# A change to a kernel

A Trainium2 kernel in Tile for eight cores. Each change is traced through the code before it is run; then its result is given, and at the end why.

## The inputs

The reference program's inputs, by name, type and shape, before any split over the cores:

~~~text
x: bfloat16 [8, 512, 32, 32]
L0_conv_norm_w: bfloat16 [512]
L0_conv_norm_b: bfloat16 [512]
L0_conv_qkv_w: bfloat16 [1536, 512]
L0_conv_qkv_b: bfloat16 [1536]
L0_conv_proj_w: bfloat16 [512, 512]
L0_conv_proj_b: bfloat16 [512]
L1_conv_gn_gamma: bfloat16 [512]
L1_conv_gn_beta: bfloat16 [512]
L1_conv_wq: bfloat16 [512, 512]
L1_conv_bq: bfloat16 [512]
L1_conv_wk: bfloat16 [512, 512]
L1_conv_bk: bfloat16 [512]
L1_conv_wv: bfloat16 [512, 512]
L1_conv_bv: bfloat16 [512]
L1_conv_wo: bfloat16 [512, 512]
L1_conv_bo: bfloat16 [512]
~~~

## The kernel

This version passes the check below.

~~~python
import math
from concourse import mybir
from concourse.libnrt import PhysicalAddress, get_dma_mask_from_physical, logical_to_physical_core_id
AF = mybir.ActivationFunctionType
ALU = mybir.AluOpType
BF = mybir.dt.bfloat16
F32 = mybir.dt.float32
AX = mybir.AxisListType
C = 512
N = 1024
CT = 4
NH = 8
HD = 64
MT = N // 128
def input_shard_spec():
    return {"x": (("core_a", "core_b", "hbm"), None, None, None)}
def _select(nc, t, ncol, base, step, mult, op, fill):
    nc.gpsimd.affine_select(
        out=t, in_=t, compare_op=op, fill=fill, base=base, pattern=[[step, ncol]], channel_multiplier=mult
    )
def kernel(tc, ins, outs):
    nc = tc.nc
    out = outs[0]
    x_d = ins["x"][0].rearrange("(t p) h w -> p t (h w)", p=128)
    outv = out.rearrange("b (t p) h w -> b p t (h w)", p=128)
    mm = nc.tensor.matmul
    V, A, G, S = nc.vector, nc.scalar, nc.gpsimd, nc.sync
    keep = tc.sbuf_pool(name="keep", bufs=1)
    psum = tc.psum_pool(name="psum", bufs=1)
    with keep as kp, psum as pp:
        def ring(dt=F32, shape=(128, 2, 512)):
            return pp.tile(list(shape), dt, name="r", tag="r", bufs=3)
        def small():
            return pp.tile([128, 16], F32, name="oS", tag=("oA", "oB")[next(tog) % 2], bufs=1)
        tog = iter(range(100000))
        x = kp.tile([128, CT, N], BF, name="x")
        y = kp.tile([128, CT, N], BF, name="y")
        kk = kp.tile([128, CT, N], BF, name="kk")
        vv = kp.tile([128, MT, C], BF, name="vv")
        yz = kp.tile([128, CT, N], BF, name="yz")
        AT = kp.tile([128, CT, C], BF, name="AT")
        WovT = kp.tile([128, CT, C], BF, name="WovT")
        wpT = kp.tile([128, CT, C], BF, name="wpT")
        vnames = [
            ("L0_conv_norm_w", 4), ("L0_conv_norm_b", 4), ("L0_conv_qkv_b", 12), ("L0_conv_proj_b", 4),
            ("L1_conv_gn_gamma", 4), ("L1_conv_gn_beta", 4), ("L1_conv_bq", 4), ("L1_conv_bv", 4), ("L1_conv_bo", 4),
        ]
        nv = sum(n for _, n in vnames)
        vraw = kp.tile([nv, 128], BF, name="vraw")
        vec = kp.tile([128, nv], BF, name="vec")
        vecf = kp.tile([128, nv], F32, name="vecf")
        ident = kp.tile([128, 128], BF, name="ident")
        grp = kp.tile([128, 128], F32, name="grp")
        ones = kp.tile([128, 128], BF, name="ones")
        onesf = kp.tile([128, 128], F32, name="onesf")
        def sm(name, shape, dt=F32):
            return kp.tile([128] + list(shape), dt, name=name)
        LO, HI = 1e-20, 1e20
        rcs = kp.tile([128, 72], F32, name="rcs")
        flags = kp.tile([1, 8, 8], F32, name="flags")
        anybad = kp.tile([1, 1], mybir.dt.int32, name="anybad")
        offs = {}
        o = 0
        for nm, n in vnames:
            offs[nm] = o
            o += n
        def col(nm, t, n=1, f=True):
            return (vecf if f else vec)[:, offs[nm] + t:offs[nm] + t + n]
        with tc.sbuf_pool(name="l0", bufs=1) as lp, tc.manual_schedule(engines={mybir.EngineType.PE}):
            h = lp.tile([128, CT, N], BF, name="h")
            q = lp.tile([128, CT, N], BF, name="q")
            k = lp.tile([128, CT, N], BF, name="k")
            va = lp.tile([128, MT, NH, HD + 1], BF, name="va")
            wT = lp.tile([128, CT, 3 * C], BF, name="wT")
            wk = lp.tile([128, CT, C], BF, name="wk")
            wq = lp.tile([128, CT, C], BF, name="wq")
            wv = lp.tile([128, CT, C], BF, name="wv")
            woT = lp.tile([128, CT, C], BF, name="woT")
            wqT = lp.tile([128, CT, C], BF, name="wqT")
            wvT = lp.tile([128, CT, C], BF, name="wvT")
            wk_d = ins["L1_conv_wk"].rearrange("(t p) c -> p t c", p=128)
            wq_d = ins["L1_conv_wq"].rearrange("(t p) c -> p t c", p=128)
            for t in range(CT):
                (S, A)[t % 2].dma_start(out=x[:, t, :], in_=x_d[:, t, :])
            for nm, n in vnames:
                G.dma_start(out=vraw[offs[nm]:offs[nm] + n, :], in_=ins[nm].rearrange("(t p) -> t p", p=128))
            S.dma_start(out=wk[:, 0:2, :], in_=wk_d[:, 0:2, :])
            A.dma_start(out=wq[:, 0:2, :], in_=wq_d[:, 0:2, :])
            S.dma_start(out=wk[:, 2:4, :], in_=wk_d[:, 2:4, :])
            A.dma_start(out=wq[:, 2:4, :], in_=wq_d[:, 2:4, :])
            wqkv = ins["L0_conv_qkv_w"]
            for lo, hi in ((0, 2 * C), (2 * C, 3 * C)):
                for t in range(CT):
                    S.dma_start_transpose(out=wT[:, t, lo:hi], in_=wqkv[lo:hi, t * 128:(t + 1) * 128])
            S.dma_start(out=wv[:], in_=ins["L1_conv_wv"].rearrange("(t p) c -> p t c", p=128))
            for nm, dst in (("L1_conv_wo", woT), ("L0_conv_proj_w", wpT), ("L1_conv_wq", wqT), ("L1_conv_wv", wvT)):
                for t in range(CT):
                    S.dma_start_transpose(out=dst[:, t, :], in_=ins[nm][:, t * 128:(t + 1) * 128])
            G.memset(ident[:], 1.0)
            _select(nc, ident[:], 128, 0, -1, 1, ALU.is_equal, 0.0)
            G.memset(grp[:], 1.0 / 16.0)
            for g in range(8):
                sl = grp[:, g * 16:(g + 1) * 16]
                _select(nc, sl, 16, -16 * g, 0, 1, ALU.is_ge, 0.0)
                _select(nc, sl, 16, 16 * g + 15, 0, -1, ALU.is_ge, 0.0)
            G.memset(ones[:], 1.0)
            G.memset(onesf[:], 1.0)
            G.memset(va[:, :, :, HD:HD + 1], 1.0)
            mhalf = kp.tile([128, 8], F32, name="mhalf")
            G.memset(mhalf[:], -0.5)
            st2 = sm("st2", [CT, 2])
            for t in (0, 2, 3):
                bs = lp.tile([128, 2, 6], F32, name="bs", bufs=4)
                for j in range(2):
                    V.bn_stats(bs[:, j, :], x[:, t, j * 512:(j + 1) * 512])
                ag = lp.tile([128, 2], F32, name="ag", bufs=4)
                V.bn_aggr(ag[:], bs[:].rearrange("p a b -> p (a b)"))
                V.tensor_copy(st2[:, t, 0:1], ag[:, 0:1])
                V.scalar_tensor_tensor(st2[:, t, 1:2], ag[:, 0:1], ag[:, 0:1], ag[:, 1:2], ALU.mult, ALU.add)
            jx = lp.tile([128, N], BF, name="jx", bufs=2)
            A.activation(jx[:], x[:, 1, :], AF.Copy, scale=1.0 / N, accum_out=st2[:, 1, 0:1])
            jx = lp.tile([128, N], BF, name="jx", bufs=2)
            A.activation(jx[:], x[:, 1, :], AF.Square, scale=1.0 / math.sqrt(N), accum_out=st2[:, 1, 1:2])
            psa = [ring(), ring()]
            def a_mm(ot):
                for ct in range(CT):
                    mm(psa[ct // 2][:, ct % 2, :], lhsT=wk[:, ot, ct * 128:(ct + 1) * 128], rhs=wq[:, ot, :], start=ot == 0, stop=ot == CT - 1)
            a_mm(0)
            pg = pp.tile([128, 16], F32, name="pg", tag="oB", bufs=1)
            mm(pg[:, 0:8], lhsT=grp[:], rhs=st2[:].rearrange("p a b -> p (a b)"), start=True, stop=True)
            a_mm(1)
            pt = pp.tile([128, nv], BF, name="pt", tag="oA", bufs=1)
            nc.tensor.transpose(pt[:], vraw[:], ident[0:nv, 0:nv])
            a_mm(2)
            a_mm(3)
            gm = sm("gm", [CT, 2])
            V.tensor_copy(gm[:].rearrange("p a b -> p (a b)"), pg[:, 0:8])
            var = sm("var", [CT])
            V.scalar_tensor_tensor(var[:], gm[:, :, 0], -1.0, gm[:, :, 0], ALU.mult, ALU.mult)
            V.tensor_tensor(var[:], gm[:, :, 1], var[:], ALU.add)
            V.tensor_scalar(var[:], var[:], 0.0, 1e-5, ALU.max, ALU.add)
            V.tensor_copy(vecf[:], pt[:])
            V.tensor_copy(vec[:], vecf[:])
            rs = sm("rs", [CT])
            G.tensor_tensor(rs[:], var[:], mhalf[:, 0:CT], ALU.pow)
            sc = sm("sc", [CT])
            sh = sm("sh", [CT])
            V.tensor_tensor(sc[:], rs[:], col("L0_conv_norm_w", 0, 4), ALU.mult)
            V.tensor_tensor(sh[:], gm[:, :, 0], sc[:], ALU.mult)
            V.tensor_tensor(sh[:], col("L0_conv_norm_b", 0, 4), sh[:], ALU.subtract)
            for t in range(CT):
                V.tensor_scalar(h[:, t, :], x[:, t, :], sc[:, t:t + 1], sh[:, t:t + 1], ALU.mult, ALU.add)
            for ct in range(CT):
                A.activation(AT[:, ct, :], psa[ct // 2][:, ct % 2, :], AF.Copy, scale=col("L1_conv_gn_gamma", ct))
            def u_qk(is_k, t, ch):
                def f(ps):
                    base = C if is_k else 0
                    for c in range(CT):
                        mm(ps, lhsT=wT[:, c, base + t * 128:base + (t + 1) * 128], rhs=h[:, c, ch * 512:(ch + 1) * 512], start=c == 0, stop=c == CT - 1)
                    yield
                    if is_k:
                        V.tensor_copy(k[:, t, ch * 512:(ch + 1) * 512], ps)
                    else:
                        V.tensor_scalar(q[:, t, ch * 512:(ch + 1) * 512], ps, col("L0_conv_qkv_b", t), None, ALU.add)
                return f
            def u_v(m):
                def f(ps):
                    for c in range(CT):
                        mm(ps, lhsT=h[:, c, m * 128:(m + 1) * 128], rhs=wT[:, c, 2 * C:3 * C], start=c == 0, stop=c == CT - 1)
                    yield
                    V.tensor_copy(va[:, m, :, 0:HD], ps.rearrange("p (a b) -> p a b", b=HD))
                return f
            def u_wov(ct):
                def f(ps):
                    for ot in range(CT):
                        mm(ps, lhsT=wv[:, ot, ct * 128:(ct + 1) * 128], rhs=woT[:, ot, :], start=ot == 0, stop=ot == CT - 1)
                    yield
                    V.tensor_scalar(WovT[:, ct, :], ps, col("L1_conv_gn_gamma", ct), None, ALU.mult)
                return f
            def run(*units):
                ps = ring()
                gens = [u(ps[:, i, :]) for i, u in enumerate(units)]
                for _ in range(2):
                    for g in gens:
                        next(g, None)
            gb = sm("gb", [CT, 2], BF)
            eq = sm("eq", [CT, 2], BF)
            ev = sm("ev", [CT, 2], BF)
            wu = sm("wu", [CT, 2], BF)
            zz = sm("zz", [CT, 2])
            pbm = sm("pbm", [CT])
            m0 = sm("m0", [1])
            msum = sm("msum", [1])
            def vec_a():
                V.tensor_reduce(msum[:], gm[:, :, 0], AX.X, ALU.add)
                ps = ring()
                mm(ps[:, 0, 0:1], lhsT=onesf[:], rhs=msum[:], start=True, stop=True)
                V.tensor_scalar(m0[:], ps[:, 0, 0:1], 1.0 / C, None, ALU.mult)
                for ct in range(CT):
                    for c in range(CT):
                        mm(ps[:, 1, ct:ct + 1], lhsT=wpT[:, c, ct * 128:(ct + 1) * 128], rhs=col("L0_conv_qkv_b", 8 + c, 1, False), start=(ct == 0 and c == 0), stop=c == CT - 1, skip_group_check=True)
                V.tensor_tensor(pbm[:], ps[:, 1, 0:4], col("L0_conv_proj_b", 0, 4), ALU.add)
                V.tensor_scalar(pbm[:], pbm[:], m0[:], None, ALU.subtract)
            def vec_b():
                V.tensor_copy(gb[:, :, 0], col("L1_conv_gn_gamma", 0, 4, False))
                V.tensor_copy(gb[:, :, 1], col("L1_conv_gn_beta", 0, 4, False))
                ps = ring()
                for i, (dst, wt_, bn) in enumerate(((eq, wqT, "L1_conv_bq"), (ev, wvT, "L1_conv_bv"))):
                    for ot in range(CT):
                        for c in range(CT):
                            mm(ps[:, i, ot * 2:ot * 2 + 2], lhsT=wt_[:, c, ot * 128:(ot + 1) * 128], rhs=gb[:, c, :], start=(c == 0 and ot == 0), stop=c == CT - 1, skip_group_check=True)
                    V.tensor_copy(dst[:, :, 0], ps[:, i, 0:8:2])
                    V.tensor_tensor(dst[:, :, 1], ps[:, i, 1:8:2], col(bn, 0, 4), ALU.add)
            def vec_c():
                ps = ring()
                for i, (wt_, e) in enumerate(((wk, eq), (woT, ev))):
                    for ct in range(CT):
                        for ot in range(CT):
                            mm(ps[:, i, ct * 2:ct * 2 + 2], lhsT=wt_[:, ot, ct * 128:(ct + 1) * 128], rhs=e[:, ot, :], start=(ct == 0 and ot == 0), stop=ot == CT - 1, skip_group_check=True)
                V.tensor_tensor(wu[:], ps[:, 0, 0:8].rearrange("p (a b) -> p a b", b=2), col("L1_conv_gn_gamma", 0, 4).unsqueeze(2).to_broadcast([128, CT, 2]), ALU.mult)
                V.tensor_copy(zz[:].rearrange("p a b -> p (a b)"), ps[:, 1, 0:8])
            on = {}
            oT = {}
            acc = {}
            def qk2(half, p, g):
                pes = []
                ss = [ring(), ring()]
                for i in range(2):
                    m = 2 * g + i
                    for hh in range(2):
                        r = slice(hh * 64, hh * 64 + 64)
                        mm(ss[i][:, hh, :], lhsT=k[r, p, m * 128:(m + 1) * 128], rhs=q[r, p, half * 512:(half + 1) * 512], start=True, stop=True)
                for i in range(2):
                    pe = lp.tile([128, 2, 512], BF, name="pe", bufs=6)
                    A.activation(pe[:], ss[i][:], AF.Exp, scale=1.0 / math.sqrt(HD))
                    pes.append(pe)
                return pes
            def pv2(half, p, g, pes):
                if g == 0:
                    acc[0] = pp.tile([128, 4, HD + 1], F32, name="oA", tag="oA", bufs=1)
                    acc[1] = pp.tile([128, 4, HD + 1], F32, name="oB", tag="oB", bufs=1)
                for i in range(2):
                    m = 2 * g + i
                    for hh in range(2):
                        for nt in range(4):
                            mm(acc[hh][:, nt, :], lhsT=pes[i][:, hh, nt * 128:(nt + 1) * 128], rhs=va[:, m, 2 * p + hh, :],
                               start=(m == 0 and nt == 0), stop=m == MT - 1, skip_group_check=True)
                if g == 3:
                    for hh in range(2):
                        i = ((half * 4 + p) * 2 + hh) * 4
                        rc = rcs[:, i:i + 4]
                        V.reciprocal(rc, acc[hh][:, :, HD])
                        V.tensor_tensor(
                            on[half][:, :, (2 * p + hh) * HD:(2 * p + hh + 1) * HD], acc[hh][:, :, 0:HD],
                            rc.unsqueeze(2).to_broadcast([128, 4, HD]), ALU.mult)
            def otr(half, ps_):
                pt = ring(BF, (128, 2, 1024))
                for i, p in enumerate(ps_):
                    for nt in range(4):
                        nc.tensor.transpose(pt[:, i, nt * 128:(nt + 1) * 128], on[half][:, nt, p * 128:(p + 1) * 128], ident[:])
                for i, p in enumerate(ps_):
                    V.tensor_copy(oT[half][:, p, :], pt[:, i, 0:512])
            ysum = sm("ysum", [8])
            ysq = sm("ysq", [8])
            def u_po(half, t):
                def f(ps):
                    for c in range(CT):
                        mm(ps, lhsT=wpT[:, c, t * 128:(t + 1) * 128], rhs=oT[half][:, c, :], start=c == 0, stop=c == CT - 1)
                    yield
                    sl = slice(half * 512, (half + 1) * 512)
                    i = half * 4 + t
                    V.scalar_tensor_tensor(y[:, t, sl], ps, pbm[:, t:t + 1], x[:, t, sl], ALU.add, ALU.add, accum_out=ysum[:, i:i + 1])
                    jk = lp.tile([128, 512], BF, name="jk", bufs=2)
                    A.activation(jk[:], y[:, t, sl], AF.Square, accum_out=ysq[:, i:i + 1])
                return f
            def u_lk(half, t, act=False):
                def f(ps):
                    sl = slice(half * 512, (half + 1) * 512)
                    for c in range(CT):
                        mm(ps, lhsT=AT[:, c, t * 128:(t + 1) * 128], rhs=y[:, c, sl], start=c == 0, stop=c == CT - 1)
                    yield
                    if act:
                        A.activation(kk[:, t, sl], ps, AF.Copy, scale=col("L1_conv_gn_gamma", t))
                    else:
                        V.tensor_scalar(kk[:, t, sl], ps, col("L1_conv_gn_gamma", t), None, ALU.mult)
                return f
            def u_lv(jt):
                def f(ps):
                    for c in range(CT):
                        mm(ps, lhsT=y[:, c, jt * 128:(jt + 1) * 128], rhs=WovT[:, c, :], start=c == 0, stop=c == CT - 1)
                    yield
                    A.copy(vv[:, jt, :], ps)
                return f
            def U(*units):
                return lambda: run(*units)
            run(u_qk(True, 0, 0), u_qk(False, 0, 0))
            run(u_v(0), u_v(1))
            fill = {
                (0, 0, 0): [U(u_qk(True, 0, 1), u_v(2))],
                (0, 0, 1): [U(u_v(3), u_v(4))],
                (0, 0, 2): [U(u_v(5), u_qk(True, 1, 0))],
                (0, 0, 3): [U(u_v(6), u_v(7)), U(u_qk(False, 1, 0))],
                (0, 1, 0): [U(u_qk(True, 1, 1))],
                (0, 1, 1): [U(u_qk(True, 2, 0))],
                (0, 1, 2): [U(u_qk(False, 2, 0))],
                (0, 1, 3): [U(u_qk(True, 2, 1))],
                (0, 2, 0): [U(u_qk(True, 3, 0))],
                (0, 2, 1): [U(u_qk(False, 3, 0))],
                (0, 2, 2): [U(u_qk(True, 3, 1))],
                (0, 2, 3): [U(u_qk(False, 0, 1))],
                (0, 3, 0): [U(u_wov(0))],
                (0, 3, 1): [vec_a],
                (0, 3, 2): [U(u_wov(1))],
                (0, 3, 3): [U(u_qk(False, 1, 1))],
                (1, 0, 0): [U(u_wov(2))],
                (1, 0, 1): [lambda: otr(0, [0, 1])],
                (1, 0, 2): [lambda: otr(0, [2, 3])],
                (1, 0, 3): [U(u_po(0, 0))],
                (1, 1, 0): [U(u_qk(False, 2, 1))],
                (1, 1, 1): [U(u_po(0, 1))],
                (1, 1, 2): [U(u_po(0, 2))],
                (1, 1, 3): [U(u_qk(False, 3, 1))],
                (1, 2, 0): [U(u_po(0, 3))],
                (1, 2, 1): [U(u_wov(3))],
                (1, 2, 2): [vec_b],
                (1, 2, 3): [U(u_lk(0, 0))],
                (1, 3, 0): [vec_c],
                (1, 3, 1): [lambda: otr(1, [0, 1])],
                (1, 3, 2): [U(u_lk(0, 1))],
            }
            seq = [(hf, p, g) for hf in range(2) for p in range(4) for g in range(4)]
            prev = None
            for hf in range(2):
                on[hf] = lp.tile([128, 4, C], BF, name="on", bufs=2)
                oT[hf] = lp.tile([128, CT, 512], BF, name="oT", bufs=2)
            for st in seq:
                pes = qk2(*st)
                if prev is not None:
                    pv2(*prev[0], prev[1])
                for f in fill.get(st, []):
                    f()
                prev = (st, pes)
            run(u_lk(0, 2), u_lk(0, 3))
            pv2(*prev[0], prev[1])
            run(u_lv(0), u_lv(1))
            otr(1, [2, 3])
            run(u_lv(2), u_lv(3))
            run(u_po(1, 0), u_po(1, 1))
            run(u_po(1, 2), u_po(1, 3))
            run(u_lk(1, 0), u_lk(1, 1, True))
            run(u_lk(1, 2), u_lk(1, 3, True))
            s2 = sm("s2", [2])
            V.tensor_reduce(s2[:, 0:1], ysum[:], AX.X, ALU.add)
            V.tensor_reduce(s2[:, 1:2], ysq[:], AX.X, ALU.add)
            ps = small()
            mm(ps[:, 0:2], lhsT=onesf[:], rhs=s2[:], start=True, stop=True)
            tot = sm("tot", [2])
            V.tensor_scalar(tot[:], ps[:, 0:2], 1.0 / (C * N), None, ALU.mult)
            v1 = sm("v1", [1])
            V.tensor_tensor(v1[:], tot[:, 0:1], tot[:, 0:1], ALU.mult)
            V.tensor_tensor(v1[:], tot[:, 1:2], v1[:], ALU.subtract)
            V.tensor_scalar(v1[:], v1[:], 0.0, 1e-5, ALU.max, ALU.add)
            rstd = sm("rstd", [1])
            G.tensor_tensor(rstd[:], v1[:], mhalf[:, 0:1], ALU.pow)
            rsc = sm("rsc", [1])
            V.tensor_scalar(rsc[:], rstd[:], 1.0 / math.sqrt(C), None, ALU.mult)
            esc = sm("esc", [1])
            V.tensor_tensor(esc[:], rstd[:], rsc[:], ALU.mult)
            nmr = sm("nmr", [1])
            V.tensor_scalar(nmr[:], tot[:, 0:1], rstd[:], -1.0, ALU.mult, ALU.mult)
            ps = small()
            for jt in range(MT):
                for c in range(CT):
                    mm(ps[:, jt * 2:jt * 2 + 2], lhsT=y[:, c, jt * 128:(jt + 1) * 128], rhs=wu[:, c, :], start=(jt == 0 and c == 0), stop=c == CT - 1, skip_group_check=True)
            kd = sm("kd", [16])
            V.tensor_copy(kd[:], ps[:])
            kb = sm("kb", [MT])
            V.scalar_tensor_tensor(kb[:], kd[:, 0:16:2], nmr[:], kd[:, 1:16:2], ALU.mult, ALU.add)
            V.tensor_scalar(kb[:], kb[:], rsc[:], None, ALU.mult)
            zc = sm("zc", [CT])
            V.scalar_tensor_tensor(zc[:], zz[:, :, 0], nmr[:], zz[:, :, 1], ALU.mult, ALU.add)
            V.scalar_tensor_tensor(zc[:], zc[:], m0[:], col("L1_conv_bo", 0, 4), ALU.add, ALU.add)
            for t in range(CT):
                V.tensor_scalar(yz[:, t, :], y[:, t, :], zc[:, t:t + 1], None, ALU.add)
        WS = [256, 256, 256, 256]
        GR = [2, 2, 2, 1]
        P, SP = mybir.EngineType.Pool, mybir.EngineType.SP
        with tc.sbuf_pool(name="l1", bufs=1, reuse_waits="tile") as lp, tc.manual_schedule(engines={mybir.EngineType.PE}):
            pieces = []
            i0 = 0
            for ch, W in enumerate(WS):
                for t0 in range(0, CT, GR[ch]):
                    pieces.append((ch, i0, W, t0, GR[ch]))
                i0 += W
            res = [lp.tile([128, g, W], BF, name=f"res{i}") for i, (ch, i0, W, t0, g) in enumerate(pieces)]
            every = [lp.tile([128, 8, g * W], BF, name=f"every{i}") for i, (ch, i0, W, t0, g) in enumerate(pieces)]
            rank0 = [list(range(8))]
            p1 = {}
            pa = {}
            R = {}
            def qk(ch, gs=(0, 1, 2, 3)):
                W = WS[ch]
                isl = slice(sum(WS[:ch]), sum(WS[:ch]) + W)
                if 0 in gs:
                    p1[ch] = lp.tile([128, MT, W], BF, name="p1", bufs=3)
                    pa[ch] = lp.tile([128, W], F32, name="pa", bufs=3)
                for g in gs:
                    s = ring()
                    for i in range(2):
                        jt = 2 * g + i
                        for c in range(CT):
                            mm(s[:, i, 0:W], lhsT=kk[:, c, jt * 128:(jt + 1) * 128], rhs=y[:, c, isl], start=c == 0, stop=c == CT - 1)
                    for i in range(2):
                        jt = 2 * g + i
                        A.activation(p1[ch][:, jt, :], s[:, i, 0:W], AF.Exp, scale=esc[:], bias=kb[:, jt:jt + 1])
                        if jt == 1:
                            V.tensor_tensor(pa[ch][:], p1[ch][:, 0, :], p1[ch][:, 1, :], ALU.add)
                        elif jt > 1:
                            V.tensor_tensor(pa[ch][:], pa[ch][:], p1[ch][:, jt, :], ALU.add)
            def denom(ch):
                W = WS[ch]
                accb = lp.tile([128, W], BF, name="accb", bufs=2)
                V.tensor_copy(accb[:], pa[ch][:])
                R[ch] = lp.tile([128, W], F32, name="R", bufs=2)
                ps = pp.tile([128, 16], F32, name="oS", tag="oA", bufs=1)
                for it in range(W // 128):
                    mm(ps[:, it:it + 1], lhsT=accb[:, it * 128:(it + 1) * 128], rhs=ones[:, 0:1], start=it == 0, stop=True, skip_group_check=True)
                rc = lp.tile([128, 4], F32, name="rc1", bufs=2)
                ro = 64 + sum(WS[:ch]) // 128
                V.reciprocal(rcs[:, ro:ro + W // 128], ps[:, 0:W // 128])
                V.tensor_scalar(rc[:, 0:W // 128], rcs[:, ro:ro + W // 128], rstd[:], None, ALU.mult)
                dg = lp.tile([128, 4, 128], BF, name="dg", bufs=2)
                for it in range(W // 128):
                    V.tensor_scalar(dg[:, it, :], ident[:], rc[:, it:it + 1], None, ALU.mult)
                return dg
            def bcast(ch, dg):
                W = WS[ch]
                psr = pp.tile([128, 512], F32, name="oR", tag="oB", bufs=1)
                mm(psr[:, 0:W], lhsT=ones[:], rhs=dg[:].rearrange("p a b -> p (a b)")[:, 0:W], start=True, stop=True)
                A.copy(R[ch][:], psr[:, 0:W])
            def pv(ch, ts):
                W = WS[ch]
                i0 = sum(WS[:ch])
                ps = ring()
                for i, t in enumerate(ts):
                    for jt in range(MT):
                        mm(ps[:, i, 0:W], lhsT=vv[:, jt, t * 128:(t + 1) * 128], rhs=p1[ch][:, jt, :], start=jt == 0, stop=jt == MT - 1)
                return ps
            def fin(ch, ps, ts):
                W = WS[ch]
                i0 = sum(WS[:ch])
                for i, t in enumerate(ts):
                    tm = lp.tile([128, W], BF, name="tm", bufs=4)
                    V.tensor_tensor(tm[:], ps[:, i, 0:W], R[ch][:], ALU.mult)
                    j = next(n for n, pc in enumerate(pieces) if pc[0] == ch and pc[3] <= t < pc[3] + pc[4])
                    V.tensor_tensor(res[j][:, t - pieces[j][3], :], tm[:], yz[:, t, i0:i0 + W], ALU.add)
            with tc.collective(replica_groups=rank0, shared_outs=[e[:] for e in every] + [flags[:]], sems=len(pieces) + 1) as cc:
                def send(j):
                    ch, i0, W, t0, g = pieces[j]
                    for arm in tc.SwitchCoreId([P, SP], n=128):
                        rank = arm.logical % 8
                        if rank:
                            dst = PhysicalAddress.from_phys(logical_to_physical_core_id(arm.logical - rank, arm.node_id_4, trn_type="TRN2"))
                            mask = get_dma_mask_from_physical(arm.pa.phys, dst.phys)
                            engs = [e for e in range(16) if mask >> e & 1][-8:]
                            cc.remote_dma(every[j][:, rank, :], res[j][:].rearrange("p a b -> p (a b)"), remote_sem=cc.sems[j], pid=dst.pnc, routing_id=dst.rid, dma_engine_mask=sum(1 << e for e in engs))
                        else:
                            if j == 0:
                                cc.wait_entry_barrier(synchronizes=[e[:] for e in every])
                            S.dma_start(out=outv[0][:, t0:t0 + g, i0:i0 + W], in_=res[j][:])
                            cc.wait_inc(cc.sems[j], 56, acquire=[every[j][:]])
                            for t in range(g):
                                S.dma_start(
                                    out=outs[0][1:8].rearrange("b (t p) h w -> p b t (h w)", p=128)[:, :, t0 + t, i0:i0 + W],
                                    in_=every[j][:, 1:8, t * W:(t + 1) * W])
                def emit(ch, halves=(0, 1)):
                    if 0 in halves:
                        dg = denom(ch)
                    for hv in halves:
                        ts = [2 * hv, 2 * hv + 1]
                        ps = pv(ch, ts)
                        if hv == 0:
                            bcast(ch, dg)
                        fin(ch, ps, ts)
                        for j, pc in enumerate(pieces):
                            if pc[0] == ch and pc[3] in ts:
                                send(j)
                qk(0)
                run(u_lv(4), u_lv(5))
                run(u_lv(6), u_lv(7))
                emit(0)
                qk(1)
                qk(2, (0, 1))
                emit(1)
                qk(2, (2, 3))
                qk(3, (0, 1))
                emit(2, (0,))
                qk(3, (2, 3))
                emit(2, (1,))
                emit(3)
                ck = lp.tile([128, 72], F32, name="ck")
                V.tensor_scalar(ck[:], rcs[:], LO, HI, ALU.max, ALU.min)
                V.tensor_tensor(ck[:], ck[:], rcs[:], ALU.is_equal)
                good = lp.tile([128, 1], F32, name="good")
                V.tensor_reduce(good[:], ck[:], AX.X, ALU.min)
                ps = pp.tile([128, 16], F32, name="oS", tag="oA", bufs=1)
                mm(ps[0:1, 0:1], lhsT=good[:], rhs=onesf[:, 0:1], start=True, stop=True)
                bad = lp.tile([1, 8], F32, name="bad")
                V.tensor_scalar(bad[:], ps[0:1, 0:1].to_broadcast([1, 8]), 127.5, None, ALU.is_lt)
                cc.remote_dma_broadcast_einops(flags[:], bad[:], remote_sem=cc.sems[len(pieces)], repeat="R p f -> S p R f")
                cc.wait_inc(cc.sems[len(pieces)], 16, acquire=[flags[:]])
                fsum = lp.tile([1, 1], F32, name="fsum")
                V.tensor_reduce(fsum[:], flags[:].rearrange("p a b -> p (a b)"), AX.X, ALU.add)
                V.tensor_copy(anybad[:], fsum[:])
        with tc.If(nc.values_load(anybad[0:1, 0:1], min_val=0, max_val=64) > 0):
            with tc.sbuf_pool(name="sp", bufs=1) as lp:
                def load_t(src):
                    raw = lp.tile([128, CT, C], BF, name="raw", bufs=2)
                    S.dma_start(out=raw[:], in_=src.rearrange("(t p) c -> p t c", p=128))
                    w = lp.tile([128, CT, C], BF, name="w", bufs=2)
                    for t in range(CT):
                        ps = ring(BF, (128, 2, 1024))
                        for ot in range(CT):
                            nc.tensor.transpose(ps[:, 0, ot * 128:(ot + 1) * 128], raw[:, ot, t * 128:(t + 1) * 128], ident[:])
                        V.tensor_copy(w[:, t, :], ps[:, 0, 0:512])
                    return w
                def linear(w, src, evac):
                    for t in range(CT):
                        for ch in range(2):
                            ps = ring()
                            for c in range(CT):
                                mm(ps[:, 0, :], lhsT=w[:, c, t * 128:(t + 1) * 128], rhs=src[:, c, ch * 512:(ch + 1) * 512], start=c == 0, stop=c == CT - 1)
                            evac(t, slice(ch * 512, (ch + 1) * 512), ps[:, 0, :])
                def values(w, src, dst):
                    for m in range(MT):
                        ps = ring()
                        for c in range(CT):
                            mm(ps[:, 0, :], lhsT=src[:, c, m * 128:(m + 1) * 128], rhs=w[:, c, :], start=c == 0, stop=c == CT - 1)
                        V.tensor_copy(dst[:, m, :], ps[:, 0, :])
                def probs(terms, scale):
                    s = ring()
                    for ch in range(2):
                        for i, (l, r) in enumerate(terms):
                            mm(s[:, ch, :], lhsT=l, rhs=r[:, ch * 512:(ch + 1) * 512], start=i == 0, stop=i == len(terms) - 1)
                    mx = lp.tile([128, 1], F32, name="mx", bufs=2)
                    V.tensor_reduce(mx[:], s[:].rearrange("p a b -> p (a b)"), AX.X, ALU.max)
                    V.tensor_scalar(mx[:], mx[:], -scale, None, ALU.mult)
                    P_ = lp.tile([128, N], BF, name="P", bufs=2)
                    sm_ = lp.tile([128, 1], F32, name="sm_", bufs=2)
                    A.activation(P_[:], s[:].rearrange("p a b -> p (a b)"), AF.Exp, bias=mx[:], scale=scale, accum_out=sm_[:])
                    V.reciprocal(sm_[:], sm_[:])
                    V.tensor_scalar(P_[:], P_[:], sm_[:], None, ALU.mult)
                    ps = ring(BF, (128, 2, 1024))
                    for m in range(MT):
                        nc.tensor.transpose(ps[:, 0, m * 128:(m + 1) * 128], P_[:, m * 128:(m + 1) * 128], ident[:])
                    PT = lp.tile([128, MT, 128], BF, name="PT", bufs=2)
                    V.tensor_copy(PT[:].rearrange("p a b -> p (a b)"), ps[:, 0, :])
                    return PT
                qs = lp.tile([128, CT, N], BF, name="qs")
                ks = lp.tile([128, CT, N], BF, name="ks")
                hs = lp.tile([128, CT, N], BF, name="hs")
                vs = lp.tile([128, MT, C], BF, name="vs")
                ons = lp.tile([128, MT, C], BF, name="ons")
                os_ = lp.tile([128, CT, N], BF, name="os_")
                for t in range(CT):
                    V.tensor_scalar(hs[:, t, :], x[:, t, :], sc[:, t:t + 1], sh[:, t:t + 1], ALU.mult, ALU.add)
                wqkv = ins["L0_conv_qkv_w"]
                linear(load_t(wqkv[0:C, :]), hs, lambda t, sl, ps: V.tensor_scalar(qs[:, t, sl], ps, col("L0_conv_qkv_b", t), None, ALU.add))
                linear(load_t(wqkv[C:2 * C, :]), hs, lambda t, sl, ps: V.tensor_copy(ks[:, t, sl], ps))
                values(load_t(wqkv[2 * C:3 * C, :]), hs, vs)
                for hd in range(NH):
                    r = slice(hd % 2 * HD, hd % 2 * HD + HD)
                    for nt in range(MT):
                        PT = probs([(qs[r, hd // 2, nt * 128:(nt + 1) * 128], ks[r, hd // 2, :])], 1.0 / math.sqrt(HD))
                        ps = ring()
                        for m in range(MT):
                            mm(ps[:, 0, 0:HD], lhsT=PT[:, m, :], rhs=vs[:, m, hd * HD:(hd + 1) * HD], start=m == 0, stop=m == MT - 1)
                        V.tensor_copy(ons[:, nt, hd * HD:(hd + 1) * HD], ps[:, 0, 0:HD])
                for t in range(CT):
                    ps = ring(BF, (128, 2, 1024))
                    for nt in range(MT):
                        nc.tensor.transpose(ps[:, 0, nt * 128:(nt + 1) * 128], ons[:, nt, t * 128:(t + 1) * 128], ident[:])
                    V.tensor_copy(os_[:, t, :], ps[:, 0, :])
                s8 = lp.tile([128, 2, 8], F32, name="s8")
                def evac_y(t, sl, ps):
                    i = t * 2 + sl.start // 512
                    V.scalar_tensor_tensor(y[:, t, sl], ps, pbm[:, t:t + 1], x[:, t, sl], ALU.add, ALU.add, accum_out=s8[:, 0, i:i + 1])
                    jk = lp.tile([128, 512], BF, name="jk", bufs=2)
                    A.activation(jk[:], y[:, t, sl], AF.Square, accum_out=s8[:, 1, i:i + 1])
                linear(load_t(ins["L0_conv_proj_w"]), os_, evac_y)
                s2 = lp.tile([128, 2], F32, name="s2")
                V.tensor_reduce(s2[:], s8[:], AX.X, ALU.add)
                ps = ring()
                mm(ps[:, 0, 0:2], lhsT=onesf[:], rhs=s2[:], start=True, stop=True)
                tot = lp.tile([128, 2], F32, name="tot")
                V.tensor_scalar(tot[:], ps[:, 0, 0:2], 1.0 / (C * N), None, ALU.mult)
                v1 = lp.tile([128, 1], F32, name="v1")
                V.tensor_tensor(v1[:], tot[:, 0:1], tot[:, 0:1], ALU.mult)
                V.tensor_tensor(v1[:], tot[:, 1:2], v1[:], ALU.subtract)
                V.tensor_scalar(v1[:], v1[:], 0.0, 1e-5, ALU.max, ALU.add)
                G.tensor_tensor(v1[:], v1[:], mhalf[:, 0:1], ALU.pow)
                s1 = lp.tile([128, 2, CT], F32, name="s1")
                V.tensor_scalar(s1[:, 0, :], col("L1_conv_gn_gamma", 0, 4), v1[:], None, ALU.mult)
                V.tensor_scalar(s1[:, 1, :], s1[:, 0, :], tot[:, 0:1], None, ALU.mult)
                V.tensor_tensor(s1[:, 1, :], col("L1_conv_gn_beta", 0, 4), s1[:, 1, :], ALU.subtract)
                for t in range(CT):
                    V.tensor_scalar(hs[:, t, :], y[:, t, :], s1[:, 0, t:t + 1], s1[:, 1, t:t + 1], ALU.mult, ALU.add)
                linear(load_t(ins["L1_conv_wq"]), hs, lambda t, sl, ps: V.tensor_scalar(qs[:, t, sl], ps, col("L1_conv_bq", t), None, ALU.add))
                linear(load_t(ins["L1_conv_wk"]), hs, lambda t, sl, ps: V.tensor_copy(ks[:, t, sl], ps))
                values(load_t(ins["L1_conv_wv"]), hs, vs)
                for nt in range(MT):
                    sl = slice(nt * 128, (nt + 1) * 128)
                    PT = probs([(qs[:, c, sl], ks[:, c, :]) for c in range(CT)], 1.0 / math.sqrt(C))
                    for t in range(CT):
                        ps = ring()
                        for m in range(MT):
                            mm(ps[:, 0, 0:128], lhsT=vs[:, m, t * 128:(t + 1) * 128], rhs=PT[:, m, :], start=m == 0, stop=m == MT - 1)
                        V.tensor_scalar(os_[:, t, sl], ps[:, 0, 0:128], col("L1_conv_bv", t), None, ALU.add)
                rb = lp.tile([128, CT], F32, name="rb")
                V.tensor_scalar(rb[:], col("L1_conv_bo", 0, 4), m0[:], None, ALU.add)
                linear(load_t(ins["L1_conv_wo"]), os_, lambda t, sl, ps: V.scalar_tensor_tensor(hs[:, t, sl], ps, rb[:, t:t + 1], y[:, t, sl], ALU.add, ALU.add))
                for i in range(4):
                    mine = lp.tile([128, CT, 256], BF, name="mine", bufs=1)
                    V.tensor_copy(mine[:], hs[:, :, i * 256:(i + 1) * 256])
                    ev = lp.tile([128, 8, CT * 256], BF, name="ev", bufs=1)
                    with tc.collective(replica_groups=rank0, shared_outs=[ev[:]], sems=1) as c2:
                        c2.remote_dma_broadcast_einops(ev[:], mine[:].rearrange("p a b -> p (a b)"), remote_sem=c2.sems[0], repeat="R p f -> S p R f")
                        c2.wait_inc(c2.sems[0], 16, acquire=[ev[:]])
                    for b in range(8):
                        S.dma_start(out=outv[b][:, :, i * 256:(i + 1) * 256], in_=ev[:, b].rearrange("p (t w) -> p t w", t=CT))
~~~

## The check

Each version is built for the chip and then run in the instruction-level simulator with its race detector on. The run must end, and the outputs must be finite and agree with the reference within bounds. A version can fail by a data race, a semaphore race, a deadlock, NaN or inf, wrong values, a read of memory that it has not written, or a refusal by the build. The simulator fills memory that was never written with NaN and refuses most reads of bytes that still belong to an earlier tile. Tile gives a tile its slot at its first write; tiles of one tag take their slots in the order in which the code first writes them, while other ready work may be reordered; a deadlock over slots is found when the kernel is built.

## Change 1, to the kernel above

~~~diff
--- before.py
+++ after.py
@@ -1,5 +1,6 @@
 import math
 from concourse import mybir
+from concourse import bass
 from concourse.libnrt import PhysicalAddress, get_dma_mask_from_physical, logical_to_physical_core_id
 AF = mybir.ActivationFunctionType
 ALU = mybir.AluOpType
@@ -121,6 +122,11 @@
             A.activation(jx[:], x[:, 1, :], AF.Copy, scale=1.0 / N, accum_out=st2[:, 1, 0:1])
             jx = lp.tile([128, N], BF, name="jx", bufs=2)
             A.activation(jx[:], x[:, 1, :], AF.Square, scale=1.0 / math.sqrt(N), accum_out=st2[:, 1, 1:2])
+            wz = lp.tile([128, 512], BF, name="wz")
+            V.memset(wz[:], 0.0)
+            wps = pp.tile([128, 512], F32, name="wps", tag="oA", bufs=1)
+            for _ in range(12):
+                mm(wps[:], lhsT=wz[:, 0:128], rhs=wz[:], start=True, stop=True)
             psa = [ring(), ring()]
             def a_mm(ot):
                 for ct in range(CT):
@@ -152,23 +158,31 @@
                 V.tensor_scalar(h[:, t, :], x[:, t, :], sc[:, t:t + 1], sh[:, t:t + 1], ALU.mult, ALU.add)
             for ct in range(CT):
                 A.activation(AT[:, ct, :], psa[ct // 2][:, ct % 2, :], AF.Copy, scale=col("L1_conv_gn_gamma", ct))
-            def u_qk(is_k, t, ch):
+            def u_qk(is_k, t, ch, act=False):
                 def f(ps):
                     base = C if is_k else 0
                     for c in range(CT):
                         mm(ps, lhsT=wT[:, c, base + t * 128:base + (t + 1) * 128], rhs=h[:, c, ch * 512:(ch + 1) * 512], start=c == 0, stop=c == CT - 1)
                     yield
-                    if is_k:
-                        V.tensor_copy(k[:, t, ch * 512:(ch + 1) * 512], ps)
+                    sl = slice(ch * 512, (ch + 1) * 512)
+                    if is_k and act:
+                        A.copy(k[:, t, sl], ps)
+                    elif is_k:
+                        V.tensor_copy(k[:, t, sl], ps)
+                    elif act:
+                        A.activation(q[:, t, sl], ps, AF.Identity, bias=col("L0_conv_qkv_b", t))
                     else:
-                        V.tensor_scalar(q[:, t, ch * 512:(ch + 1) * 512], ps, col("L0_conv_qkv_b", t), None, ALU.add)
+                        V.tensor_scalar(q[:, t, sl], ps, col("L0_conv_qkv_b", t), None, ALU.add)
                 return f
-            def u_v(m):
+            def u_v(m, act=False):
                 def f(ps):
                     for c in range(CT):
                         mm(ps, lhsT=h[:, c, m * 128:(m + 1) * 128], rhs=wT[:, c, 2 * C:3 * C], start=c == 0, stop=c == CT - 1)
                     yield
-                    V.tensor_copy(va[:, m, :, 0:HD], ps.rearrange("p (a b) -> p a b", b=HD))
+                    if act:
+                        A.copy(va[:, m, :, 0:HD], ps.rearrange("p (a b) -> p a b", b=HD))
+                    else:
+                        V.tensor_copy(va[:, m, :, 0:HD], ps.rearrange("p (a b) -> p a b", b=HD))
                 return f
             def u_wov(ct):
                 def f(ps):
@@ -284,23 +298,31 @@
                     else:
                         V.tensor_scalar(kk[:, t, sl], ps, col("L1_conv_gn_gamma", t), None, ALU.mult)
                 return f
-            def u_lv(jt):
+            def u_lv(jt, act=False):
                 def f(ps):
                     for c in range(CT):
                         mm(ps, lhsT=y[:, c, jt * 128:(jt + 1) * 128], rhs=WovT[:, c, :], start=c == 0, stop=c == CT - 1)
                     yield
-                    A.copy(vv[:, jt, :], ps)
+                    if act:
+                        A.copy(vv[:, jt, :], ps)
+                    else:
+                        V.tensor_copy(vv[:, jt, :], ps)
                 return f
+            def run1(u, tag):
+                g = u(pp.tile([128, 512], F32, name="o1", tag=tag, bufs=1)[:])
+                next(g, None)
+                next(g, None)
             def U(*units):
                 return lambda: run(*units)
-            run(u_qk(True, 0, 0), u_qk(False, 0, 0))
-            run(u_v(0), u_v(1))
+            run(u_qk(True, 0, 0), u_qk(False, 0, 0, True))
+            run1(u_v(0), "oA")
+            run1(u_v(1), "oB")
             fill = {
-                (0, 0, 0): [U(u_qk(True, 0, 1), u_v(2))],
-                (0, 0, 1): [U(u_v(3), u_v(4))],
-                (0, 0, 2): [U(u_v(5), u_qk(True, 1, 0))],
-                (0, 0, 3): [U(u_v(6), u_v(7)), U(u_qk(False, 1, 0))],
-                (0, 1, 0): [U(u_qk(True, 1, 1))],
+                (0, 0, 0): [U(u_qk(True, 0, 1, True), u_v(2))],
+                (0, 0, 1): [U(u_v(3, True), u_v(4))],
+                (0, 0, 2): [U(u_v(5), u_qk(False, 1, 0, True))],
+                (0, 0, 3): [U(u_qk(True, 1, 0, True), u_v(6)), U(u_v(7))],
+                (0, 1, 0): [U(u_qk(True, 1, 1, True))],
                 (0, 1, 1): [U(u_qk(True, 2, 0))],
                 (0, 1, 2): [U(u_qk(False, 2, 0))],
                 (0, 1, 3): [U(u_qk(True, 2, 1))],
@@ -308,25 +330,25 @@
                 (0, 2, 1): [U(u_qk(False, 3, 0))],
                 (0, 2, 2): [U(u_qk(True, 3, 1))],
                 (0, 2, 3): [U(u_qk(False, 0, 1))],
-                (0, 3, 0): [U(u_wov(0))],
-                (0, 3, 1): [vec_a],
+                (0, 3, 0): [U(u_wov(0)), vec_a],
+                (0, 3, 1): [U(u_qk(False, 1, 1))],
                 (0, 3, 2): [U(u_wov(1))],
-                (0, 3, 3): [U(u_qk(False, 1, 1))],
-                (1, 0, 0): [U(u_wov(2))],
-                (1, 0, 1): [lambda: otr(0, [0, 1])],
-                (1, 0, 2): [lambda: otr(0, [2, 3])],
-                (1, 0, 3): [U(u_po(0, 0))],
-                (1, 1, 0): [U(u_qk(False, 2, 1))],
-                (1, 1, 1): [U(u_po(0, 1))],
-                (1, 1, 2): [U(u_po(0, 2))],
-                (1, 1, 3): [U(u_qk(False, 3, 1))],
-                (1, 2, 0): [U(u_po(0, 3))],
-                (1, 2, 1): [U(u_wov(3))],
-                (1, 2, 2): [vec_b],
-                (1, 2, 3): [U(u_lk(0, 0))],
-                (1, 3, 0): [vec_c],
+                (0, 3, 3): [U(u_wov(2))],
+                (1, 0, 0): [U(u_qk(False, 2, 1))],
+                (1, 0, 1): [lambda: otr(0, [0, 1]), lambda: otr(0, [2, 3])],
+                (1, 0, 2): [U(u_po(0, 0))],
+                (1, 0, 3): [U(u_po(0, 1))],
+                (1, 1, 0): [U(u_po(0, 2))],
+                (1, 1, 1): [U(u_po(0, 3))],
+                (1, 1, 2): [U(u_qk(False, 3, 1))],
+                (1, 1, 3): [U(u_wov(3))],
+                (1, 2, 0): [U(u_lk(0, 0))],
+                (1, 2, 1): [U(u_lk(0, 1))],
+                (1, 2, 2): [U(u_lk(0, 2)), vec_b],
+                (1, 2, 3): [U(u_lk(0, 3))],
+                (1, 3, 0): [U(u_lv(0)), vec_c],
                 (1, 3, 1): [lambda: otr(1, [0, 1])],
-                (1, 3, 2): [U(u_lk(0, 1))],
+                (1, 3, 2): [lambda: otr(1, [2])],
             }
             seq = [(hf, p, g) for hf in range(2) for p in range(4) for g in range(4)]
             prev = None
@@ -340,11 +362,10 @@
                 for f in fill.get(st, []):
                     f()
                 prev = (st, pes)
-            run(u_lk(0, 2), u_lk(0, 3))
+            run(u_lv(1, True))
             pv2(*prev[0], prev[1])
-            run(u_lv(0), u_lv(1))
-            otr(1, [2, 3])
-            run(u_lv(2), u_lv(3))
+            run(u_lv(2, True), u_lv(3, True))
+            otr(1, [3])
             run(u_po(1, 0), u_po(1, 1))
             run(u_po(1, 2), u_po(1, 3))
             run(u_lk(1, 0), u_lk(1, 1, True))
@@ -486,8 +507,8 @@
                             if pc[0] == ch and pc[3] in ts:
                                 send(j)
                 qk(0)
-                run(u_lv(4), u_lv(5))
-                run(u_lv(6), u_lv(7))
+                run(u_lv(4, True), u_lv(5))
+                run(u_lv(6, True), u_lv(7))
                 emit(0)
                 qk(1)
                 qk(2, (0, 1))
@@ -495,7 +516,8 @@
                 qk(2, (2, 3))
                 qk(3, (0, 1))
                 emit(2, (0,))
-                qk(3, (2, 3))
+                qk(3, (2,))
+                qk(3, (3,))
                 emit(2, (1,))
                 emit(3)
                 ck = lp.tile([128, 72], F32, name="ck")
@@ -568,14 +590,18 @@
                 linear(load_t(wqkv[0:C, :]), hs, lambda t, sl, ps: V.tensor_scalar(qs[:, t, sl], ps, col("L0_conv_qkv_b", t), None, ALU.add))
                 linear(load_t(wqkv[C:2 * C, :]), hs, lambda t, sl, ps: V.tensor_copy(ks[:, t, sl], ps))
                 values(load_t(wqkv[2 * C:3 * C, :]), hs, vs)
-                for hd in range(NH):
-                    r = slice(hd % 2 * HD, hd % 2 * HD + HD)
+                qh = lp.tile([HD, NH, N], BF, name="qh")
+                kh = lp.tile([HD, NH, N], BF, name="kh")
+                for src, dst in ((qs, qh), (ks, kh)):
+                    for hh in range(2):
+                        S.dma_start(out=dst[:, hh:NH:2, :], in_=src[hh * HD:(hh + 1) * HD, :, :])
+                with tc.For_i(0, NH, 1) as hd:
                     for nt in range(MT):
-                        PT = probs([(qs[r, hd // 2, nt * 128:(nt + 1) * 128], ks[r, hd // 2, :])], 1.0 / math.sqrt(HD))
+                        PT = probs([(qh[:, bass.ds(hd, 1), nt * 128:(nt + 1) * 128].rearrange("p a n -> p (a n)"), kh[:, bass.ds(hd, 1), :].rearrange("p a n -> p (a n)"))], 1.0 / math.sqrt(HD))
                         ps = ring()
                         for m in range(MT):
-                            mm(ps[:, 0, 0:HD], lhsT=PT[:, m, :], rhs=vs[:, m, hd * HD:(hd + 1) * HD], start=m == 0, stop=m == MT - 1)
-                        V.tensor_copy(ons[:, nt, hd * HD:(hd + 1) * HD], ps[:, 0, 0:HD])
+                            mm(ps[:, 0, 0:HD], lhsT=PT[:, m, :], rhs=vs[:, m, bass.ds(hd * HD, HD)], start=m == 0, stop=m == MT - 1)
+                        V.tensor_copy(ons[:, nt, bass.ds(hd * HD, HD)], ps[:, 0, 0:HD])
                 for t in range(CT):
                     ps = ring(BF, (128, 2, 1024))
                     for nt in range(MT):
@@ -608,8 +634,8 @@
                 linear(load_t(ins["L1_conv_wq"]), hs, lambda t, sl, ps: V.tensor_scalar(qs[:, t, sl], ps, col("L1_conv_bq", t), None, ALU.add))
                 linear(load_t(ins["L1_conv_wk"]), hs, lambda t, sl, ps: V.tensor_copy(ks[:, t, sl], ps))
                 values(load_t(ins["L1_conv_wv"]), hs, vs)
-                for nt in range(MT):
-                    sl = slice(nt * 128, (nt + 1) * 128)
+                with tc.For_i(0, MT, 1) as nt:
+                    sl = bass.ds(nt * 128, 128)
                     PT = probs([(qs[:, c, sl], ks[:, c, :]) for c in range(CT)], 1.0 / math.sqrt(C))
                     for t in range(CT):
                         ps = ring()
~~~

### Trace

Step 1. The diff, hunk by hunk.
- Import of `bass`, used only for `bass.ds`.
- Warm-up: `wz` (bf16, 1 KiB per partition, pool l0) and `wps` (PSUM, tag `oA`), written by 12 matmuls and never read.
- `u_qk` and `u_v` gain `act`: ScalarE evacuates into `q`, `k` or `va`.
- `u_lv` gains `act` with VectorE as the default; `run1` puts one unit into tag `oA` or `oB`.
- `fill` and the l0 tail are reordered; `otr(1, [2, 3])` is split.
- l1: `u_lv(4..7)` are divided between engines; `qk(3, (2, 3))` becomes two calls.
- Fallback: `qh` and `kh` (16 KiB each on 64 partitions), four SBUF-to-SBUF DMAs, and two `tc.For_i` loops with dynamic slices.

Step 2. PSUM. `ring` is 2 x 512 fp32 = 4 KiB, so two banks; three buffers make six. `oA` and `oB` add one each, eight in all. `wps` and `o1` are 512 fp32 = 2048 bytes, one bank exactly, the same as the existing `oR`. No tag grows past a bank.

Step 3. Does `oA` deadlock at the start? First writes in PE order are `wps`, `pt`, `o1` of `u_v(0)`, `acc[0]`. `wps` has only PE accessors, so it is released after its last matmul; its only input is `V.memset(wz[:], 0.0)`, which waits on nothing from PE. `pt` is freed by `V.tensor_copy(vecf[:], pt[:])`, `o1` by `V.tensor_copy(va[...])`. On `oB`: `pg`, freed by the copy to `gm`; `o1` of `u_v(1)`; then `acc[1]`. Every release depends on PE work earlier in program order.

Step 4. Does the ring deadlock? `psa` holds two slots until the four `AT` activations, which need gamma from `vecf`, written from `pt`, already transposed in PE order. The first `run` takes the third slot. From then on each ring is evacuated by operations depending only on earlier PE work. `qk2` needs `pe` slots: two per step, six buffers, and `pv2` of step n-1 precedes the fills of step n, so at most four are pending when two more are wanted. Two fills in one step, as in `(0, 3, 0)`, merely take successive rings. No cycle appears.

Step 5. ScalarE evacuations. `A.activation(q[:, t, sl], ps, AF.Identity, bias=col("L0_conv_qkv_b", t))`: input is PSUM fp32 [128,512], bias is fp32 [128,1] from `vecf`, output is bf16 in SBUF. The Trainium skill's ScalarE page computes func(scale*in+bias) and lists identity among the fillers of every table set, so the value equals the VectorE add. `A.copy(va[:, m, :, 0:HD], ...)` has [128,8,64] on both sides, and columns 64 were set by GpSimd's memset, disjoint. Could two engines meet in one bank? In `run(u_qk(True,0,0), u_qk(False,0,0,True))` VectorE reads `ps[:,0,:]`, ScalarE `ps[:,1,:]`: separate 2 KiB banks. The same holds for `U(u_v(5), u_qk(False,1,0,True))` and for `u_lv(4, True), u_lv(5)`.

Step 6. Are `q`, `k` and `va` written in program order before use? Half 0, p=0: `k(0,0)`, `q(0,0)` precede the loop; `k(0,1)` is in (0,0,0), needed when m=4 at (0,0,2). `va` 0 and 1 precede; `pv2(0,0,1)` runs at (0,0,2) and needs 2, 3, filled at (0,0,0) and (0,0,1); `pv2(0,0,2)` runs at (0,0,3) before its fills and needs 4, 5, filled at (0,0,1), (0,0,2); 6 and 7 come in (0,0,3), used at (0,1,0). `q(1,0)` is at (0,0,2), `k(1,0)` at (0,0,3), needed at (0,1,0); `k(1,1)` at (0,1,0), needed at (0,1,2). Half 1: `q(0,1)` at (0,2,3), `q(1,1)` at (0,3,1), `q(2,1)` at (1,0,0), `q(3,1)` at (1,1,2); needed at (1,0,0), (1,1,0), (1,2,0), (1,3,0). All sixteen units remain.

Step 7. The later consumers. `pv2(0,3,3)` runs at (1,0,0), so `on[0]` is complete for both `otr` at (1,0,1). `u_po(0,0)` at (1,0,2) has `oT[0]`, and `pbm` from `vec_a` at (0,3,0). `y` half 0 is finished at (1,1,1); `u_lk(0,0)` starts at (1,2,0). `u_wov` 0..3 sit at (0,3,0), (0,3,2), (0,3,3), (1,1,3), all before `u_lv(0)` at (1,3,0). `vec_b` at (1,2,2) writes `eq`, `ev` before `vec_c` at (1,3,0).

Step 8. Is `otr(1, [2])` too early? At st=(1,3,0) the loop calls `pv2(1,2,3)`, whose g==3 branch writes p=2 of `on[1]`; (1,3,2) is later. `otr(1, [3])` follows the final `pv2`. `oT[1]` therefore has all four p before `u_po(1, 0)`. The indices `u_lv(0..3)` touch only columns 0..511 of `y`; 4..7 still follow `u_po(1, *)`. `u_lk(0,0..3)` each occur once.

Step 9. l1: `qk(3, (2,))` then `qk(3, (3,))` visit the same g in the same order, and `if 0 in gs` allocates nothing either way. `vv` 4..7 are all written before `pv(0, ...)`.

Step 10. Space. l0 grows by 1 KiB against roughly 157 KiB in all. The fallback holds about 92 KiB plus 32 new plus about 55 in `kp`, near 180 of some 208 KiB.

Step 11. Fallback head layout. Old head hd lived at partitions (hd%2)*64, block hd//2. `dst[:, hh:NH:2, :]` gets `src[hh*HD:(hh+1)*HD, :, :]`: hh=1 puts block t into hd=2t+1. Shapes are [64,4,1024] on both sides. Every partition comes from dim 0, as the Trainium skill's SBUF page demands. Head 0, head 3 (hh=1, t=1) and head 7 (hh=1, t=3) agree. K=64 from partition 0 for both operands.

Step 12. Dynamic slices. `qh[:, bass.ds(hd, 1), nt*128:...]` is [64,1,128], merged to [64,128]; the merged dimension has size 1, so only element steps of 1 remain. `vs[:, m, bass.ds(hd * HD, HD)]` reaches 448+64=512 at hd=7, in bounds; `bass.ds(nt * 128, 128)` reaches 1024. `ons` and `os_` are fully covered over 8 trips before their readers.

Step 13. Slots across the back edge. Loop 1 takes 3 rings per nt, 24 per trip; loop 2 takes 2+4=6 per trip. `mx`, `P`, `PT` live only within a trip, and the back edge is a full barrier. No tile allocated in a body is read outside it. Whether the builder accepts `For_i` inside `tc.If` and a register offset in `lhsT` is not shown by the printed lines; no line refuses it.

Step 14. Weighing. No fault was followed to a failure. The riskiest new access is the register-offset operand `qh[:, bass.ds(hd, 1), ...]` within a loop nested in the `If`; its data is closed by the four `S.dma_start(out=dst[:, hh:NH:2, :], ...)` that fill both tiles beforehand. In the main path the tightest is `otr(1, [2])`, closed by `pv2(*prev[0], prev[1])` at (1,3,0). The residual doubt is a build refusal in the fallback. The forecast is a pass.

Verdict before the run: it passes the check (chance of passing: 78 in 100).

### Result

The version passed the check.

## Why change 1 passed

A near version read memory that it had not written, or went out of bounds:

~~~text
concourse.bass_interp.WorkerFailure: Worker process crashed during simulation: 1 (exit code 1), 2 (exit code 1), 3 (exit code 1), 4 (exit code 1), 5 (exit code 1), 6 (exit code 1), 7 (exit code 1), 8 (exit code 1)
Worker 1 raised RuntimeError: Attempt to read data for sbuf tensor va_126 (id: 27) accessed memory that's partially uninitialized
(The other workers' errors are in this exception's `raised`, and on stderr.)
~~~

From that version to this one:

~~~diff
--- before.py
+++ after.py
@@ -322,6 +322,6 @@
                 (0, 0, 1): [U(u_v(3, True), u_v(4))],
                 (0, 0, 2): [U(u_v(5), u_qk(False, 1, 0, True))],
-                (0, 0, 3): [U(u_qk(True, 1, 0, True), u_v(6))],
-                (0, 1, 0): [U(u_v(7), u_qk(True, 1, 1, True))],
+                (0, 0, 3): [U(u_qk(True, 1, 0, True), u_v(6)), U(u_v(7))],
+                (0, 1, 0): [U(u_qk(True, 1, 1, True))],
                 (0, 1, 1): [U(u_qk(True, 2, 0))],
                 (0, 1, 2): [U(u_qk(False, 2, 0))],
~~~

The place that could most easily break is the read of `va` in step (0,1,0). `qk2` comes first there, then `pv2(*prev[0], prev[1])`, and only then the fills. That `pv2` is (0,0,3), so m = 2*3 + i gives 6 and 7, and it reads `va[:, 6, ...]` and `va[:, 7, ...]`. Both must already be written in program order, because a dependency tracker can only make a read wait for a write that the code has issued before it.

This version has `(0, 0, 3): [U(u_qk(True, 1, 0, True), u_v(6)), U(u_v(7))]`, so both blocks are issued in the step before that read. The near version placed `u_v(7)` in the fills of (0,1,0), after the read. Its message, that `va_126` "accessed memory that's partially uninitialized", fits the bytes: `G.memset(va[:, :, :, HD:HD + 1], 1.0)` had set column 64 of block 7, while columns 0 to 63 had no writer yet. The message does not name the instruction, but `pv2` holds the only read of `va` in the code, and the call for (0,0,3) is the first that reads block 7; the only lines that differ move that block's writer behind it.

The rule comes from the code's order and the message. The fallback's branch depends on `anybad`; its values are not settled by this pass if the branch was not taken.

On a chip. No chip run of this version is shown, and a pass in the simulator leaves that open.

The trace in hindsight. Step 6 decided it: it notes that `pv2` runs "before its fills" and places blocks "6 and 7" in (0,0,3), used at (0,1,0).

Step 14 is false where it says "In the main path the tightest is `otr(1, [2])`": that is two steps after its `pv2` at (1,3,0), whereas `u_v(7)` and `u_v(5)` are each read in the very next step.

Step 4's "at most four are pending when two more are wanted" is loose: two are pending, and four live with the new pair, of six.

Step 13 left the builder's acceptance of `For_i` inside `tc.If` and of a register offset in `lhsT` to unseen behaviour; the pass settles acceptance, not the fallback's values.

To carry over. When producers are moved between slots of a software-pipelined schedule, find where in each step the delayed consumer stands relative to the fills, and, where it stands ahead of them, check that every block it reads is issued in an earlier step's fills or before the loop.
